# A change to a kernel

A Trainium2 kernel in raw Bass. Each change is traced through the code before it is run; then its result is given, and at the end why.

## The inputs

From the reference program:

~~~python
kernel_name = 'mk_adaln_ffn_d2_seqx_r2_0e5e32'
~~~

The reference program's inputs, by name, type and shape:

~~~text
x: float32 [32, 128, 1024]
itok_B_1_198: int32 [32]
itok_B_0_6: int32 [32]
L0_cond_weights: float32 [200, 128, 128]
L0_ffn_gate_w: float32 [64, 1024]
L0_ffn_wg: float32 [64, 1024, 384]
L0_ffn_wu: float32 [64, 1024, 384]
L0_ffn_wd: float32 [64, 384, 1024]
L1_cond_W: float32 [1024, 1024]
L1_cond_A: float32 [8, 16, 1024]
L1_cond_Bm: float32 [8, 1024, 16]
L1_cond_scalings: float32 [8]
L1_ffn_base_w: float32 [1024, 1024]
L1_ffn_base_b: float32 [1024]
L1_ffn_router_w: float32 [8, 1024]
L1_ffn_router_b: float32 [8]
L1_ffn_lora_A: float32 [8, 1024, 16]
L1_ffn_lora_B: float32 [8, 16, 1024]
~~~

## The kernel

This version passes the check below. Parts that the changes do not touch are left out, as marked.

~~~python
from contextlib import ExitStack
import concourse.bass as bass
from concourse import mybir
F32 = mybir.dt.float32
F32R = mybir.dt.float32r
BF16 = mybir.dt.bfloat16
I32 = mybir.dt.int32
ALU = mybir.AluOpType
ACT = mybir.ActivationFunctionType
AX_X = mybir.AxisListType.X
P = 128
NB = 32
D = 1024
E = 64
I = 384
CAP = 256
TOK = NB * P
NA = 8
R = 16
# ... lines 20 to 24 left out
UN = 1536
NRAW = 4
NHL = 8
NY = 4
NS = 3
# ... lines 30 to 33 left out
        self.eng, self.sem, self.n = eng, sem, 0
# ... lines 35 to 40 left out
def adaln_ffn_kernel(nc, x, cond, adap, w0, gate_w, wg, wu, wd, W, A, Bm, scal,
# ... lines 42 to 45 left out
    yd = nc.dram_tensor("yd", (TOK + 2 * P, D), F32, kind="Internal").ap()
    yd4 = yd.rearrange("t (f s) -> (t f) s", f=4)
# ... lines 48 to 53 left out
    with ExitStack() as ctx:
        def sb(name, shape, dt, stack=None):
            return (stack or ctx).enter_context(nc.sbuf_tensor(name, shape, dt))
        def sem(name):
            return ctx.enter_context(nc.semaphore(name))
        ps = ctx.enter_context(nc.psum_tensor("ps", [P, 8, 512], F32))
        def bank(b, a=0, z=512, p=P):
            return ps[0:p, b, a:z]
        ident = sb("ident", [P, P], F32)
# ... lines 63 to 66 left out
        pf = sb("pf", [P, 1], F32)
        t128 = sb("t128", [P, 2, E], F32)
        rowi = sb("rowi", [P, 2 * E], I32)
        toki = sb("toki", [P, 2 * E], I32)
# ... lines 71 to 78 left out
        raw = sb("raw", [P, NRAW, UN], F32, moe)
        rt0 = ExitStack()
        wall = sb("wall", [P, 16, P], F32, rt0)
        yrow = sb("yrow", [P, NY, D], F32, rt0)
        rt0.close()
        hH = sb("hH", [P, 3, CAP], F32R, moe)
        hL = sb("hL", [P, 3, CAP], F32R, moe)
# ... lines 86 to 90 left out
        gu = sb("gu", [P, 2, CAP], F32, moe)
        sil = sb("sil", [P, CAP], F32, moe)
        prod = sb("prod", [P, CAP], F32, moe)
# ... lines 94 to 100 left out
        wy = sb("wy", [P, NB, E], F32, rt)
        yT = sb("yT", [P, 2, 8, P], F32, rt)
        gT = sb("gT", [P, 8, P], F32, rt)
        gw = raw[0:E, 0, 0:D]
        gwp = raw[0:E, 1, 0:D]
# ... lines 106 to 126 left out
        Xg = sb("Xg", [P, 2, 4, 256], F32, moe)
        XR = sb("XR", [P, 2, 4, 8, 32], F32, moe)
        XX = sb("XX", [P, 2, 8, 2 * CAP], F32R, moe)
# ... lines 130 to 132 left out
        ML = sb("ML", [P, 8, MW], F32R)
# ... lines 134 to 166 left out
        mgL = sb("mgL", [P, P], F32R)
        osb = sb("osb", [P, 3, D], F32)
        d_small, d_bc, d_gw, d_la = sem("d_small"), sem("d_bc"), sem("d_gw"), sem("d_la")
        d_z = sem("d_z")
        d_ad = [sem(f"d_ad{i}") for i in range(2)]
        d_x = [sem(f"d_x{i}") for i in range(4)]
        d_as = [sem(f"d_as{i}") for i in range(4)]
        d_ys = [sem(f"d_ys{i}") for i in range(NY)]
        d_ts = [sem(f"d_ts{i}") for i in range(4)]
        d_wy = sem("d_wy")
        s_lgc = sem("s_lgc")
        d_w = [sem(f"d_w{i}") for i in range(8)]
        WG = [(b, b + 1) for b in range(4)] + [(b, b + 7) for b in range(4, NB, 7)]
        wgroup = {b: g for g, (lo, hi) in enumerate(WG) for b in range(lo, hi)}
        s_pc, s_cst, s_cidx, s_dv, s_zr = sem("s_pc"), sem("s_cst"), sem("s_cidx"), sem("s_dv"), sem("s_zr")
        s_gt, s_gte = sem("s_gt"), sem("s_gte")
        s_Y, s_yr, s_T, s_yT, s_lg = sem("s_Y"), sem("s_yr"), sem("s_T"), sem("s_yT"), sem("s_lg")
        s_z, s_e, s_wy, s_mask, s_cum = sem("s_z"), sem("s_e"), sem("s_wy"), sem("s_mask"), sem("s_cum")
        s_cte, s_cb, s_idx = sem("s_cte"), sem("s_cb"), sem("s_idx")
        d_raw = [sem(f"d_raw{i}") for i in range(NRAW)]
# ... lines 187 to 192 stand in the diff
        d_wg = [sem(f"d_wg{i}") for i in range(2)]
        s_vt, s_vh, s_vl, s_i4, s_gwp = sem("s_vt"), sem("s_vh"), sem("s_vl"), sem("s_i4"), sem("s_gwp")
        d_sc = sem("d_sc")
        d_bw = [sem(f"d_bw{i}") for i in range(5)]
        d_wr = [sem(f"d_wr{i}") for i in range(2)]
        s_bf, s_bh, s_bl, s_wh, s_wl = sem("s_bf"), sem("s_bh"), sem("s_bl"), sem("s_wh"), sem("s_wl")
        s_m, s_mh, s_ml = sem("s_m"), sem("s_mh"), sem("s_ml")
        d_ab, d_bi = sem("d_ab"), sem("d_bi")
        d_x1 = [sem(f"d_x1{i}") for i in range(6)]
        d_xq = [sem(f"d_xq{i}") for i in range(2)]
        s_xr, s_arp = sem("s_xr"), sem("s_arp")
        d_o = [sem(f"d_o{i}") for i in range(3)]
        s_at, s_ath, s_atl, s_lbh, s_lbl = sem("s_at"), sem("s_ath"), sem("s_atl"), sem("s_lbh"), sem("s_lbl")
        s_xh, s_xl = sem("s_xh"), sem("s_xl")
        s_xa, s_xat, s_xah, s_xal = sem("s_xa"), sem("s_xat"), sem("s_xah"), sem("s_xal")
        d_at, d_m8, s_xc, s_k8 = sem("d_at"), sem("d_m8"), sem("s_xc"), sem("s_k8")
        d_ga = [sem(f"d_ga{i}") for i in range(2)]
        d_gm = [sem(f"d_gm{i}") for i in range(2)]
        s_mz, s_xz = sem("s_mz"), sem("s_xz")
        s_mm, s_z2, s_e2, s_mg, s_mt, s_mth, s_mtl = [sem(n) for n in ("s_mm", "s_z2", "s_e2", "s_mg", "s_mt", "s_mth", "s_mtl")]
        s_lo, s_fin, s_pb, s_pad = sem("s_lo"), sem("s_fin"), sem("s_pb"), sem("s_pad")
        units, pos = [], {}
        def stream(kinds, e):
            for k in kinds:
                pos[(k, e)] = len(units)
                units.append((k, e))
        for e in range(E):
            stream(["gA", "uA", "gB", "uB", "dA", "dB"], e)
        def unit_src(n):
            k, e = units[n]
            h = 0 if k[1] == "A" else 1
            if k[0] == "d":
                return wd[e].rearrange("(j p) h -> p j h", p=P)[:, :, h * 512:(h + 1) * 512]
            v = (wg if k[0] == "g" else wu)[e].rearrange("(p k) i -> p k i", k=8)
            return v[:, 4 * h:4 * h + 4, :]
        def unit_dst(n):
            j = 3 if units[n][0][0] == "d" else 4
            return raw[:, n % NRAW, :].rearrange("p (j c) -> p j c", j=j)
        def wait_retired(eng, n):
            k, e = units[n]
            if k[0] == "d":
                eng.wait_ge(s_dn, 4 * (e + 1))
            else:
                eng.wait_ge(s_up, 3 * (e + 1))
        SB = [0, 1, 4, 5]
        def bcast(ap1, n):
            return ap1.rearrange("(a n) -> a n", a=1).to_broadcast([P, n])
        block = ctx.enter_context(nc.Block())
        @block.sync
        def _(eng):
            eng.dma_start(condi[:, :], bcast(cond, NB)).then_inc(d_small, 16)
            eng.dma_start(gw, gate_w).then_inc(d_gw, 16)
            eng.dma_start(adi[:, :], bcast(adap, NB)).then_inc(d_bc, 16)
            for a in range(NA):
                eng.dma_start(scp[R * a:R * a + R, :],
                              scal[a:a + 1].rearrange("(a n) -> a n", a=1).to_broadcast([R, 1])).then_inc(d_bc, 16)
# ... lines 249 to 255 stand in the diff
                        eng.wait_ge(s_Y, 2 * (i - 3))
                        if i % 4 < NS:
                            eng.wait_ge(d_as[i % 4], 16 * (i // 4))
                    eng.dma_start(xt[:, i % 4, :], x_r[i * P:(i + 1) * P, :]).then_inc(d_x[i % 4], 16)
                if i == 20:
                    eng.wait_ge(s_zr, 1)
                    for c in range(2):
                        r0 = TOK + c * P
                        for q in range(4):
                            eng.dma_start(yd[r0:r0 + P, q * 256:(q + 1) * 256], zrow[:, :]).then_inc(d_z, 16)
                            eng.dma_start(acc[r0:r0 + P, q * 256:(q + 1) * 256], zrow[:, 0:256]).then_inc(d_z, 16)
                        eng.dma_start(wdr[r0:r0 + P, :], zrow[:, 0:E]).then_inc(d_z, 16)
                    eng.dma_start(tab[E * NB:E * NB + 1, :], zrow[0:1, 0:P]).then_inc(d_z, 16)
                if i >= 1 and (i - 1) % 4 < NS:
                    j = i - 1
                    eng.wait_ge(d_x[j % 4], 16 * (j // 4 + 1))
                    eng.dma_start(acc[j * P:(j + 1) * P, :], xt[:, j % 4, :]).then_inc(d_as[j % 4], 16)
            rest = [i for i in range(NB) if i % 4 >= NS]
            def fill(n):
                i = rest[n]
                if n >= 2:
                    eng.wait_ge(d_ad[n % 2], 16 * (n // 2))
                eng.dma_start(acc[i * P:(i + 1) * P, :], x_r[i * P:(i + 1) * P, :]).then_inc(d_ad[n % 2], 16)
            for n in range(len(units)):
# ... lines 280 to 285 stand in the diff
                        fill(k)
                if n >= 8 and n - 8 + FILL < len(rest):
                    fill(n - 8 + FILL)
                if n >= 100 and n % 4 == 0 and n < 100 + 4 * NA:
                    e = (n - 100) // 4
                    with nc.allow_non_contiguous_dma(reason="64-byte rows"):
                        eng.dma_start(laR[:, :, e, :],
                                      lora_A[e].rearrange("(q p) r -> p q r", p=P)).then_inc(d_la, 16)
                        eng.dma_start(bmR[:, :, e, :],
                                      Bm[e].rearrange("(q p) r -> p q r", p=P)).then_inc(d_la, 16)
            def load_w(k):
                with nc.allow_non_contiguous_dma(reason="128-byte runs"):
                    for f in range(4):
                        c = f * 256 + 32 * k
                        eng.dma_start(wr(k)[:, :, 32 * f:32 * f + 32],
                                      W.rearrange("(q p) d -> p q d", p=P)[:, :, c:c + 32]).then_inc(d_wr[k % 2], 16)
            def load_b(j):
                if j >= 4:
                    eng.wait_ge(s_bf, 2 * j - 5)
                eng.dma_start(x1[:, SB[j % 4], :], base_w[j * P:(j + 1) * P, :]).then_inc(d_bw[j % 4], 16)
            eng.wait_ge(s_L, len(units) - 2)
# ... lines 307 to 309 left out
            eng.wait_ge(s_L, len(units))
# ... lines 311 to 318 left out
            eng.dma_start(ar, A.rearrange("a r d -> (a r) d")).then_inc(d_ab, 16)
# ... lines 320 to 372 left out
        def _(eng):
            ch = Count(eng, s_pc)
            eng.memset(ident[:, :], 0.0)
            eng.memset(ones[:, :], 1.0)
            ch.link(eng.memset(tri[:, :], 1.0))
            eng.affine_select(out=ident[:, :], in_=ident[:, :], compare_op=ALU.not_equal, fill=1.0,
# ... lines 379 to 381 left out
            eng.iota(pf[:, :], [[0, 1]], base=0, channel_multiplier=1, allow_small_or_imprecise_dtypes=True)
            eng.iota(slot[:, :], [[P, 2]], base=0, channel_multiplier=1, allow_small_or_imprecise_dtypes=True)
            eng.iota(dum[:, :], [[P, 2]], base=TOK, channel_multiplier=1, allow_small_or_imprecise_dtypes=True)
            eng.iota(e32[:, :, :], [[0, 2], [NB, E]], base=0, channel_multiplier=0,
                     allow_small_or_imprecise_dtypes=True).then_inc(s_cst, 1)
            eng.wait_ge(s_cidx, 1)
            for b in range(NB):
                if b >= 16:
                    eng.wait_ge(s_Y, 2 * (b - 15))
                eng.indirect_dma_start(wall[:, b % 16, :], None, w0_r,
                                       bass.IndirectOffsetOnAxis(ap=cidx[:, b:b + 1], axis=0))\
                   .then_inc(d_w[wgroup[b]], 16)
            def gather_tab(e):
                if e == 0:
                    for s in range(4):
                        eng.wait_ge(d_ts[s], 16 * (NB // 4))
                    eng.wait_ge(d_z, 16 * 19)
                    eng.wait_ge(s_idx, 1)
                if e >= 2:
                    eng.wait_ge(s_tok, 2 * (e - 1))
                for c in range(2):
# ... lines 403 to 419 stand in the diff
                                               bass.IndirectOffsetOnAxis(ap=idx4[:, e % 4, i:i + 1], axis=0))\
                           .then_inc(d_xg[c], 16)
            def gather_w(e):
                if e >= 2:
                    eng.wait_ge(s_wc, e - 1)
                else:
                    eng.wait_ge(d_wy, 16 * NB // 4)
                for c in range(2):
                    eng.indirect_dma_start(Wg[:, e % 2, c, :], None, wdr,
                                           bass.IndirectOffsetOnAxis(ap=toki[:, c * E + e:c * E + e + 1], axis=0))\
                       .then_inc(d_wg[e % 2], 16)
            def scatter(e):
                if e >= 1:
                    eng.wait_ge(d_sc, 32 * e)
                else:
                    for s in range(2):
                        eng.wait_ge(d_ad[s], 16 * ((4 - NS) * (NB // 4) // 2))
                for c in range(2):
                    eng.wait_ge(s_out, 4 * e + 2 * c + 2)
                    eng.indirect_dma_start(acc, bass.IndirectOffsetOnAxis(ap=toki[:, c * E + e:c * E + e + 1], axis=0),
# ... lines 440 to 446 stand in the diff
            gather_w(1)
            for e in range(E + 1):
                if e + 3 < E:
                    gather_tab(e + 3)
                if e >= 1:
                    scatter(e - 1)
                if e + 2 < E:
                    gather_x(e + 2)
                    gather_w(e + 2)
            eng.wait_ge(d_sc, 32 * E)
            def gather_a(t):
                if t >= 2:
                    eng.wait_ge(s_xc, t - 1)
                else:
                    eng.wait_ge(d_at, 32)
                eng.indirect_dma_start(ats[:, t % 2, :], None, atd,
                                       bass.IndirectOffsetOnAxis(ap=aidx[:, t:t + 1], axis=0)).then_inc(d_ga[t % 2], 16)
            def gather_m(t):
                if t >= 2:
                    eng.wait_ge(s_k8, t - 1)
                eng.indirect_dma_start(m8[0:3 * R, t % 2, :].bitcast(F32), None, m8d,
                                       bass.IndirectOffsetOnAxis(ap=midx[0:3 * R, t:t + 1], axis=0))\
# ... lines 469 to 486 left out
        def _(eng):
            eng.wait_ge(s_cst, 1)
            eng.wait_ge(s_gwp, 1)
            for k in range(8):
                mm = eng.transpose(bank(4, k * E, (k + 1) * E), gwp[:, k * P:(k + 1) * P], ident[0:E, 0:E])
            mm.then_inc(s_gt, 1)
# ... lines 493 to 501 left out
            def turn(i):
                eng.wait_ge(s_yr, 2 * i + 2)
                for f in range(2):
# ... lines 505 to 507 left out
                    for q in range(4):
                        k = 4 * f + q
                        mm = eng.transpose(bank(2 + f, q * P, (q + 1) * P), yrow[:, i % NY, k * P:(k + 1) * P],
                                           ident[:, :])
                    mm.then_inc(s_T, 1)
            def logits(i):
# ... lines 514 to 517 left out
                    eng.wait_ge(s_lgc, i - 1)
                for k in range(8):
                    mm = eng.matmul(bank(4 + i % 2, 0, E), yT[:, i % 2, k, :], gT[:, k, 0:E], start=(k == 0), stop=(k == 7))
                mm.then_inc(s_lg, 1)
            def counts(i):
                eng.wait_ge(s_mask, 2 * i + 2)
                if i >= 2:
                    eng.wait_ge(s_cte, i - 1)
                b = 6 + i % 2
                eng.matmul(bank(b, 0, P, E), mask[:, i % 4, :], tri[:, :], start=True, stop=(i == 0))
                if i:
                    eng.matmul(bank(b, 0, P, E), macc[:, (i - 1) % 4, :], ones[:, :], start=False, stop=True)
                eng.matmul(bank(b, P, P + E), ones[:, :], macc[:, i % 4, :], start=True, stop=True)\
                   .then_inc(s_cum, 1)
            for i in range(NB + 4):
                if i < NB:
                    condition(i)
                if 1 <= i <= NB:
                    turn(i - 1)
                if 2 <= i <= NB + 1:
# ... lines 538 to 543 stand in the diff
                    n = 3 * e + b
                    if n >= 2:
                        eng.wait_ge(s_gs, n - 1)
                    for g, kind in enumerate("gu"):
                        out = 2 * (n % 2) + g
                        for k in range(8):
                            u = pos[(kind + ("A" if k < 4 else "B"), e)]
                            if b == 0 and k % 4 == 0:
                                eng.wait_ge(s_L, u + 1)
                            s, o = (u + 2) % NHL, (k % 4) * I + b * P
                            wh, wl, xx = HR[:, s, o:o + P], LR[:, s, o:o + P], XX[:, e % 2, k, :]
                            if k == 0:
                                eng.matmul(bank(out), wh, xx, start=True, stop=False)
                                eng.matmul(bank(out, 0, CAP), wl, xx[:, 0:CAP], start=False, stop=False)
                            else:
                                eng.matmul(bank(out, 0, CAP), wl, xx[:, 0:CAP], start=False, stop=False)
                                mm = eng.matmul(bank(out), wh, xx, start=False, stop=(k == 7))
                    mm.then_inc(s_up, 1)
            def down(e):
                eng.wait_ge(s_L, pos[("dB", e)] + 1)
                for j in range(3):
                    eng.wait_ge(s_hl, 3 * e + j + 1)
                    for o in range(4):
                        c, h = divmod(o, 2)
# ... lines 568 to 570 left out
                        for m, (X, Wt) in enumerate([(hH, HR), (hL, HR), (hH, LR)]):
                            mm = eng.matmul(bank(4 + o), X[:, j, c * P:(c + 1) * P], Wt[:, s, j * 512:(j + 1) * 512],
                                            start=(j == 0 and m == 0), stop=(j == 2 and m == 2))
                        if j == 2:
                            mm.then_inc(s_dn, 1)
                        if e == E - 1 and j >= 1:
                            turn_b(8 * (j - 1) + 2 * o)
                            turn_b(8 * (j - 1) + 2 * o + 1)
            def turn_b(n):
                if n == 0:
                    eng.wait_ge(d_bw[4], 16)
                    eng.wait_ge(s_gs, 3 * E)
                    for q in range(8):
                        mm = eng.transpose(bank(0, q * NA, (q + 1) * NA), x1[0:NA, 2, q * P:(q + 1) * P],
                                           ident[0:NA, 0:NA])
                else:
                    j, f = divmod(n - 1, 2)
                    eng.wait_ge(d_bw[j % 4], 16 * (j // 4 + 1))
                    if n >= 4:
                        eng.wait_ge(s_bl, n - 2)
                    for r in range(4):
                        q = 4 * f + r
# ... lines 593 to 598 stand in the diff
            turn_b(16)
            eng.wait_ge(s_bl, 18)
            for j in range(9):
                eng.wait_ge(s_wl, j + 1)
                if j >= 2:
                    eng.wait_ge(s_ml, j - 1)
                if j == 1:
                    eng.wait_ge(s_out, 4 * E)
                if j == 3:
                    eng.wait_ge(s_arp, 1)
                    for f in range(2):
                        for r in range(4):
                            q = 4 * f + r
                            mm = eng.transpose(bank(6 + f, r * P, (r + 1) * P), arp[:, q * P:(q + 1) * P], ident[:, :])
                        mm.then_inc(s_at, 1)
                b0 = 3 * (j % 2)
                for q in range(8):
                    for m, (X, Y) in enumerate([(WH, BH), (WH, BL), (WL, BH)]):
                        for g, (a, z) in enumerate(CG):
                            mm = eng.matmul(bank(b0 + g, 0, z - a), X[:, j % 2, q, :], Y[:, q, a:z],
                                            start=(q == 0 and m == 0), stop=(q == 7 and m == 2))
                mm.then_inc(s_m, 1)
            def turn_a(t):
                eng.wait_ge(s_xa, t + 1)
                eng.transpose(bank(6, 0, P), xas[:, :], ident[:, :]).then_inc(s_xat, 1)
            def adapter(t):
# ... lines 625 to 627 left out
                for g, (a, z) in enumerate(CG):
                    i = o if g == 2 else 0
                    mm = eng.matmul(bank(b0 + g, i, i + z - a), xaS[:, :], m8[:, t % 2, a:z], start=False, stop=True,
                                    skip_group_check=True)
                mm.then_inc(s_k8, 1)
            def turn_m(t):
# ... lines 634 to 636 left out
                eng.transpose(bank(7, 0, P), mg[:, :], ident[:, :]).then_inc(s_mt, 1)
            def lora(t):
# ... lines 639 to 642 left out
                for m, (X, Y) in enumerate([(mgH, lbH), (mgH, lbL), (mgL, lbH)]):
                    for g, (a, z) in enumerate(CG):
                        z = min(z, D)
                        i = o if g == 2 else 0
                        mm = eng.matmul(bank(b0 + g, i, i + z - a), X[:, :], Y[:, a:z], start=False, stop=(m == 2),
                                        skip_group_check=True)
                mm.then_inc(s_lo, 1)
            for t in range(NB):
# ... lines 651 to 657 left out
                for k in range(8):
                    xh, xl = xTH[:, t % 4, k, :], xTL[:, t % 4, k, :]
                    for m, (X, Y) in enumerate([(xh, MH), (xh, ML), (xl, MH)]):
                        for n, a in enumerate((0, 392, c2)):
                            mm = eng.matmul(bank(b0 + n, 0, 392), X, Y[:, k, a:a + 392],
                                            start=(k == 0 and m == 0), stop=(k == 7 and m == 2))
                    if k == 7:
                        mm.then_inc(s_mm, 1)
# ... lines 666 to 678 left out
        def _(eng):
            def evac_y(i):
                if i >= NY:
                    eng.wait_ge(d_ys[i % NY], 16 * (i // NY))
                    eng.wait_ge(s_T, 2 * (i - NY) + 2)
                for h in range(2):
                    eng.wait_ge(s_Y, 2 * i + h + 1)
                    eng.activation(yrow[:, i % NY, :].rearrange("q (f j a) -> q f a j", f=4, j=8)[:, 2 * h:2 * h + 2],
                                   bank(h).rearrange("q (f a j) -> q f a j", f=2, j=8), ACT.Copy).then_inc(s_yr, 1)
            def store_y(i):
                eng.wait_ge(s_yr, 2 * i + 2)
                eng.dma_start(yd[i * P:(i + 1) * P, :], yrow[:, i % NY, :]).then_inc(d_ys[i % NY], 16)
            def copy_l(i):
# ... lines 692 to 694 left out
                eng.activation(lgs[:, i % 4, :], bank(4 + i % 2, 0, E), ACT.Copy).then_inc(s_lgc, 1)
# ... lines 696 to 698 left out
            def copy_c(i):
# ... lines 700 to 703 left out
                eng.activation(ct[:, i % 4, :], bank(6 + i % 2, 0, P, E), ACT.Copy)
                eng.activation(cb[:, i % 4, :], bank(6 + i % 2, P, P + E), ACT.Copy).then_inc(s_cte, 1)
            def store_c(i):
                eng.wait_ge(s_cte, i + 1)
                eng.dma_start(tab_v[i], ct[:, i % 4, :]).then_inc(d_ts[i % 4], 16)
            def store_w(i):
                eng.wait_ge(s_wy, i + 1)
                a = i - 3
                eng.dma_start(wdr[a * P:(i + 1) * P, :].rearrange("(b q) e -> q b e", q=P),
                              wy[:, a:i + 1, :]).then_inc(d_wy, 16)
            for i in range(NB + 8):
                if 3 <= i < NB + 3:
                    copy_l(i - 3)
                if 4 <= i < NB + 4:
                    exps(i - 4)
                if 5 <= i < NB + 5:
                    copy_c(i - 5)
                if i < NB:
                    evac_y(i)
                if 1 <= i <= NB:
                    store_y(i - 1)
                if 6 <= i < NB + 6:
                    store_c(i - 6)
                if i >= 8 and (i - 7) % 4 == 0:
# ... lines 728 to 750 stand in the diff
                               ACT.Copy).then_inc(s_vh, 1)
            def copy_2(n):
                eng.wait_ge(s_up, n + 1)
                if n:
                    eng.wait_ge(s_hp, n)
                b0 = 2 * (n % 2)
                eng.activation(gu[:, :, :], ps[:, b0:b0 + 2, CAP:2 * CAP], ACT.Copy).then_inc(s_c2, 1)
            def silu(n):
                eng.wait_ge(s_gs, n + 1)
                eng.activation(sil[:, :], gu[:, 0, :], ACT.Silu).then_inc(s_sl, 1)
            def high_h(n):
                e, b = divmod(n, 3)
                eng.wait_ge(s_hp, n + 1)
                if e:
                    eng.wait_ge(s_dn, 4 * e)
                eng.activation(hH[:, b, :], prod[:, :], ACT.Copy).then_inc(s_hh, 1)
            def result(e, c, h):
                if e:
                    eng.wait_ge(d_sc, 32 * e)
                eng.wait_ge(s_wc, e + 1)
                eng.wait_ge(s_dn, 4 * e + 2 * c + h + 1)
                eng.activation(ot[:, c, h * 512:(h + 1) * 512], bank(4 + 2 * c + h), ACT.Copy,
                               scale=wcol[:, c * E + e:c * E + e + 1]).then_inc(s_out, 1)
            def high_b(n):
                eng.wait_ge(s_bf, n + 1)
                if n == 0:
                    eng.activation(BH[:, :, D:D + NA], bank(0, 0, 64).rearrange("p (q a) -> p q a", q=8), ACT.Copy)\
                       .then_inc(s_bh, 1)
                else:
                    j, f = divmod(n - 1, 2)
                    eng.activation(BH[:, 4 * f:4 * f + 4, j * P:(j + 1) * P],
# ... lines 782 to 791 stand in the diff
                    spread(e + 2)
                if e >= 1:
                    for o in range(4):
                        result(e - 1, o // 2, o % 2)
                if 1 <= e < E - 1:
                    high_x(e + 1, 0)
                    high_x(e + 1, 1)
                split("dB", e)
                copy_2(3 * e)
                silu(3 * e)
                high_h(3 * e)
                if e + 1 < E:
                    split("gA", e + 1)
                copy_2(3 * e + 1)
                if e == 0:
                    spread(2)
                silu(3 * e + 1)
                high_h(3 * e + 1)
                if e == 0:
                    high_x(1, 0)
                    high_x(1, 1)
                if e + 1 < E:
                    split("uA", e + 1)
# ... lines 815 to 817 left out
                if e + 1 < E:
                    for k in ("gB", "uB", "dA"):
                        split(k, e + 1)
            eng.wait_ge(d_la, 16 * 16)
            eng.activation(BH[:, :, D + NA:NX], laR[:, :, :, :].rearrange("p q a r -> p q (a r)"), ACT.Copy)\
# ... lines 823 to 831 left out
            def high_w(j):
# ... lines 833 to 840 left out
                eng.activation(WH[:, j % 2, :, :], src, ACT.Copy).then_inc(s_wh, 1)
            def high_m(j):
# ... lines 843 to 845 left out
                if k == 8:
                    eng.activation(MH[:, 7, 0:784].rearrange("p (g n) -> p g n", g=2), ps[:, b0:b0 + 2, 0:392], ACT.Copy,
                                   scale=scp[:, 0:1])
                    eng.activation(MH[:, 7, 784:NX], bank(b0 + 2, 0, NX - 784), ACT.Copy, scale=scp[:, 0:1])\
# ... lines 850 to 855 left out
                eng.activation(MH[:, k, 0:784].rearrange("p (g n) -> p g n", g=2), ps[:, b0:b0 + 2, 0:392], ACT.Copy)
                eng.activation(MH[:, k, 784 + R:NX + R], bank(b0 + 2, 0, NX - 784), ACT.Copy).then_inc(s_mh, 1)
            def high_t():
                for f in range(2):
                    eng.wait_ge(s_at, f + 1)
                    eng.activation(MH[:, 6, 0:D].rearrange("p (a k r) -> p k a r", a=NA, k=8)[:, 4 * f:4 * f + 4],
                                   bank(6 + f).rearrange("p (k a r) -> p k a r", k=4, a=NA), ACT.Copy).then_inc(s_ath, 1)
# ... lines 863 to 871 left out
            def high_r(t):
# ... lines 873 to 875 left out
                eng.activation(xTH[:, t % 4, :, :].rearrange("p j (q t) -> p q j t", q=4), xr[:, t % 2, :, :, :],
                               ACT.Copy).then_inc(s_xh, 1)
            def copy_a(t):
# ... lines 879 to 882 left out
                for h, T in enumerate((MH, ML)):
                    mm = eng.activation(T[:, :, c:c + R],
                                        ats[:, t % 2, h * P:(h + 1) * P].rearrange("p (k r) -> p k r", k=8), ACT.Copy)
                mm.then_inc(s_xc, 1)
            def high_a(t):
# ... lines 888 to 890 left out
                eng.activation(xaS[:, :], bank(6, 0, P), ACT.Copy).then_inc(s_xah, 1)
# ... lines 892 to 896 left out
            def high_g(t):
# ... lines 898 to 900 left out
                eng.activation(mgH[:, :], bank(7, 0, P), ACT.Copy).then_inc(s_mth, 1)
# ... lines 902 to 906 left out
            eng.activation(lbH[:, :], lb, ACT.Copy).then_inc(s_lbh, 1)
# ... lines 908 to 922 left out
        def _(eng):
# ... lines 924 to 932 left out
            eng.tensor_scalar(cidx[:, :], condi[:, :], float(P), pf[:, 0:1], ALU.mult, ALU.add).then_inc(s_cidx, 1)
            eng.wait_ge(d_gw, 16)
            for f in range(4):
                mm = eng.tensor_copy(gwp.rearrange("e (f j a) -> e f j a", f=4, j=8)[:, f],
                                     gw.rearrange("e (f a j) -> e f j a", f=4, j=8)[:, f])
            mm.then_inc(s_gwp, 1)
# ... lines 939 to 941 left out
            eng.tensor_scalar(aidx[:, :], adi[:, :], float(P), pf[:, 0:1], ALU.mult, ALU.add)
            eng.tensor_scalar(pq[:, 0:1], pf[:, 0:1], float(R), float(P - R), ALU.is_ge, ALU.mult)
            ch.link(eng.tensor_scalar(pq[:, 1:2], pf[:, 0:1], float(2 * R), float(P - R), ALU.is_ge, ALU.mult))
            ch.link(eng.tensor_tensor(pq[:, 2:3], pq[:, 0:1], pq[:, 1:2], ALU.add))
            ch.link(eng.tensor_tensor(pq[:, 3:4], pq[:, 2:3], pf[:, 0:1], ALU.add))
# ... lines 947 to 956 left out
            def shift(i):
                eng.wait_ge(s_dv, seen["m", i])
                b = i % 4
                eng.tensor_scalar(z8[:, b, :], top8[:, b, :], top8[:, b, 0:1], ZMIN, ALU.subtract, ALU.max)
                eng.tensor_scalar(zz[:, b, :], lgs[:, b, :], top8[:, b, 0:1], ZMIN, ALU.subtract, ALU.max)\
# ... lines 962 to 991 left out
            def tiles(i):
                eng.wait_ge(s_cte, i + 1)
# ... lines 994 to 1008 left out
                    tiles(i - 6)
                if 0 <= a - 1 < NB:
                    weigh(a - 1)
                if 0 <= a < NB:
                    choose(a)
                if 0 <= a - 1 < NB:
                    invert(a - 1)
                if 1 <= i <= NB:
                    evac_t(i - 1, 1)
                if 0 <= a < NB:
                    marks(a)
                if 0 <= a - 1 < NB:
                    share(a - 1)
            eng.wait_ge(s_cb, NB)
            eng.tensor_scalar(t128[:, :, :], tacc[:, :, :], float(P), None, ALU.mult)
            ch.link(eng.tensor_tensor(rowi[:, :].rearrange("p (c e) -> p c e", c=2), tacc[:, :, :], e32[:, :, :],
                                      ALU.add))
            eng.engine_nop().then_inc(s_idx, 1)
            def split(k, e):
                n = pos[(k, e)]
# ... lines 1029 to 1048 stand in the diff
                b0 = 2 * (n % 2)
                eng.wait_ge(s_c2, n + 1)
                eng.tensor_tensor(gu[:, :, :], ps[:, b0:b0 + 2, 0:CAP], gu[:, :, :], ALU.add).then_inc(s_gs, 1)
            def product(n):
                eng.wait_ge(s_sl, n + 1)
                if n:
                    eng.wait_ge(s_hh, n)
                eng.tensor_tensor(prod[:, :], sil[:, :], gu[:, 1, :], ALU.mult).then_inc(s_hp, 1)
            def low_h(n):
                eng.wait_ge(s_hh, n + 1)
                eng.tensor_tensor(hL[:, n % 3, :], prod[:, :], hH[:, n % 3, :].bitcast(F32), ALU.subtract)\
                   .then_inc(s_hl, 1)
            def count(e):
                eng.wait_ge(d_g[e % 2], 32 * (e // 2 + 1))
                for c in range(2):
                    ins = eng.tensor_scalar(Gj[:, c, :], G[:, e % 2, c, :], slot[:, c:c + 1], None,
                                            ALU.is_le, ALU.add, accum_out=cnt[:, c:c + 1])
                    seen["t", e] = ch.mark(ins)
            def token(e):
                eng.wait_ge(s_dv, seen["t", e])
                for c in range(2):
                    n = ch.mark(eng.tensor_scalar(tokf[:, e % 4, c:c + 1], t128[:, c, e:e + 1], cnt[:, c:c + 1],
                                                  dum[:, c:c + 1], ALU.add, ALU.min))
                eng.wait_ge(s_dv, n)
                eng.tensor_copy(toki[:, :].rearrange("p (c e) -> p c e", c=2)[:, :, e], tokf[:, e % 4, :])\
                   .then_inc(s_tok, 2)
            def column(e):
                eng.wait_ge(d_wg[e % 2], 32 * (e // 2 + 1))
                eng.tensor_copy(wcol[:, :].rearrange("p (c e) -> p c e", c=2)[:, :, e], Wg[:, e % 2, :, e])\
                   .then_inc(s_wc, 1)
            split("gA", 0)
# ... lines 1080 to 1094 stand in the diff
                    turn_x(e + 1, 0)
                    turn_x(e + 1, 1)
                    if e + 2 < E:
                        index(e + 2)
                    low_x(e + 1, 0)
                    low_x(e + 1, 1)
                join(3 * e)
                if 1 <= e < E - 1:
                    column(e + 1)
                product(3 * e)
                low_h(3 * e)
                split("dB", e)
                if e == 0:
                    count(2)
                    token(2)
                join(3 * e + 1)
                if 1 <= e < E - 3:
                    count(e + 3)
                product(3 * e + 1)
                if 1 <= e < E - 3:
                    token(e + 3)
                low_h(3 * e + 1)
                if e == 0:
                    index(2)
                    for c in range(2):
                        turn_x(1, c)
                    for c in range(2):
                        low_x(1, c)
# ... lines 1123 to 1125 left out
                if e + 1 < E:
                    split("gA", e + 1)
# ... lines 1128 to 1130 left out
                if e + 1 < E:
                    for k in ("uA", "gB", "uB", "dA"):
                        split(k, e + 1)
            eng.wait_ge(s_up, 3 * E)
            eng.wait_ge(s_bh, 1)
            eng.tensor_tensor(BL[:, :, D + NA:NX], laR[:, :, :, :].rearrange("p q a r -> p q (a r)"),
                              BH[:, :, D + NA:NX].bitcast(F32), ALU.subtract).then_inc(s_bl, 1)
            for n in range(17):
                eng.wait_ge(s_bh, n + 2)
                if n == 0:
                    ins = eng.tensor_tensor(BL[:, :, D:D + NA], bank(0, 0, 64).rearrange("p (q a) -> p q a", q=8),
                                            BH[:, :, D:D + NA].bitcast(F32), ALU.subtract)
                else:
                    j, f = divmod(n - 1, 2)
                    a = (slice(None), slice(4 * f, 4 * f + 4), slice(j * P, (j + 1) * P))
                    ins = eng.tensor_tensor(BL[a], bank(n % 4).rearrange("p (q n) -> p q n", q=4),
                                            BH[a].bitcast(F32), ALU.subtract)
                ins.then_inc(s_bl, 1)
            def low_w(j):
# ... lines 1150 to 1152 left out
                eng.tensor_tensor(WL[:, j % 2, :, :], src, WH[:, j % 2, :, :].bitcast(F32), ALU.subtract)\
# ... lines 1154 to 1158 left out
            def low_m(j):
# ... lines 1160 to 1162 left out
                if k == 8:
                    for g, (a, z) in enumerate(CG):
                        mm = eng.scalar_tensor_tensor(ML[:, 7, a:z], bank(b0 + g, 0, z - a), scp[:, 0:1],
                                                      MH[:, 7, a:z].bitcast(F32), ALU.mult, ALU.subtract)
                    mm.then_inc(s_ml, 1)
                    return
                eng.tensor_tensor(ML[:, k, 0:784].rearrange("p (g n) -> p g n", g=2), ps[:, b0:b0 + 2, 0:392],
                                  MH[:, k, 0:784].rearrange("p (g n) -> p g n", g=2).bitcast(F32), ALU.subtract)
                eng.tensor_tensor(ML[:, k, 784 + R:NX + R], bank(b0 + 2, 0, NX - 784),
                                  MH[:, k, 784 + R:NX + R].bitcast(F32), ALU.subtract).then_inc(s_ml, 1)
            def permute_a():
                eng.wait_ge(d_ab, 32)
                for f in range(4):
                    mm = eng.tensor_copy(arp.rearrange("p (j f i) -> p f j i", f=4, j=8)[:, f],
                                         ar.rearrange("p (f j i) -> p f j i", f=4, j=8)[:, f])
                mm.then_inc(s_arp, 1)
            def low_t():
                for f in range(2):
                    eng.wait_ge(s_ath, f + 1)
                    a = (slice(None), slice(4 * f, 4 * f + 4))
                    eng.tensor_tensor(ML[:, 6, 0:D].rearrange("p (a k r) -> p k a r", a=NA, k=8)[a],
                                      bank(6 + f).rearrange("p (k a r) -> p k a r", k=4, a=NA),
                                      MH[:, 6, 0:D].rearrange("p (a k r) -> p k a r", a=NA, k=8)[a].bitcast(F32),
                                      ALU.subtract).then_inc(s_atl, 1)
# ... lines 1187 to 1201 left out
            def low_r(t):
# ... lines 1203 to 1205 left out
                eng.tensor_tensor(xTL[:, t % 4, :, :].rearrange("p j (q t) -> p q j t", q=4), xr[:, t % 2, :, :, :],
                                  xTH[:, t % 4, :, :].rearrange("p j (q t) -> p q j t", q=4).bitcast(F32),
                                  ALU.subtract).then_inc(s_xl, 1)
# ... lines 1209 to 1217 left out
            def low_a(t):
                eng.wait_ge(s_xah, t + 1)
                eng.tensor_tensor(xaS[2 * R:3 * R, :], ps[2 * R:3 * R, 6, 0:P], xaS[2 * R:3 * R, :].bitcast(F32),
                                  ALU.subtract).then_inc(s_xal, 1)
            def gate_of(t):
# ... lines 1223 to 1231 left out
                ch.link(eng.tensor_scalar(z2[:, 0:NA], lg2[:, :], mx2[:, 0:1], ZMIN, ALU.subtract, ALU.max))
# ... lines 1233 to 1245 left out
            def low_g(t):
                eng.wait_ge(s_mth, t + 1)
                eng.tensor_tensor(mgL[:, :], bank(7, 0, P), mgH[:, :].bitcast(F32), ALU.subtract)\
# ... lines 1249 to 1263 left out
            eng.tensor_tensor(lbL[:, :], lb, lbH[:, :].bitcast(F32), ALU.subtract).then_inc(s_lbl, 1)
# ... lines 1265 to 1300 left out
~~~

## The check

Each version is built for the chip and then run in the instruction-level simulator with its race detector on. The run must end, and the outputs must be finite and agree with the reference within bounds. A version can fail by a data race, a semaphore race, a deadlock, NaN or inf, wrong values, a read of memory that it has not written, or a refusal by the build. The simulator fills memory that was never written with NaN and refuses most reads of bytes that still belong to an earlier tile.

## Change 1, to the kernel above

~~~diff
--- before.py
+++ after.py
@@ -187,6 +187,7 @@
         s_H, s_L, s_up, s_dn = sem("s_H"), sem("s_L"), sem("s_up"), sem("s_dn")
         s_tq, s_f, s_c2, s_gs = sem("s_tq"), sem("s_f"), sem("s_c2"), sem("s_gs")
         s_hh, s_hl = sem("s_hh"), sem("s_hl")
+        s_x0, s_h0 = sem("s_x0"), sem("s_h0")
         s_sl, s_hp, s_out, s_tok, s_wc = sem("s_sl"), sem("s_hp"), sem("s_out"), sem("s_tok"), sem("s_wc")
         d_g = [sem(f"d_g{i}") for i in range(2)]
         d_xg = [sem(f"d_xg{i}") for i in range(2)]
@@ -249,7 +250,16 @@
             def load_unit(n):
                 if n >= NRAW:
                     eng.wait_ge(s_L, n - NRAW + 1)
-                eng.dma_start(unit_dst(n), unit_src(n)).then_inc(d_raw[n % NRAW], 16)
+                if n < NRAW:
+                    k = units[n][0]
+                    v = (wg if k[0] == "g" else wu)[0].rearrange("(f a h j) i -> j h a f i", f=4, a=32, h=2)
+                    f0 = 0 if k[1] == "A" else 2
+                    d = raw[:, n, :].rearrange("p (f h i) -> p h f i", f=2, h=2)
+                    for j in range(4):
+                        for h in range(2):
+                            eng.dma_start(d[32 * j:32 * j + 32, h], v[j, h, :, f0:f0 + 2]).then_inc(d_raw[n], 16)
+                else:
+                    eng.dma_start(unit_dst(n), unit_src(n)).then_inc(d_raw[n % NRAW], 16)
             for i in range(NB + 1):
                 if i < NB:
                     if i >= 4:
@@ -280,6 +290,9 @@
                 if n < NRAW:
                     i = NB - NRAW + n
                     eng.wait_ge(d_ys[i % NY], 16 * (i // NY + 1))
+                if n == NRAW:
+                    eng.wait_ge(d_xg[0], 16)
+                    eng.wait_ge(d_xg[1], 16)
                 load_unit(n)
                 if n == 7:
                     for k in range(FILL):
@@ -403,17 +416,25 @@
                     eng.indirect_dma_start(G[:, e % 2, c, :], None, tab,
                                            bass.IndirectOffsetOnAxis(ap=rowi[:, c * E + e:c * E + e + 1], axis=0))\
                        .then_inc(d_g[e % 2], 16)
+            def gather_rows():
+                for s in range(NY):
+                    eng.wait_ge(d_ys[s], 16 * len(range(s, NB, NY)))
+                eng.wait_ge(s_tok, 2)
+                for c in range(2):
+                    eng.indirect_dma_start(Xg[:, c, :, :].rearrange("p q s -> p (q s)"), None, yd,
+                                           bass.IndirectOffsetOnAxis(ap=toki[:, c * E:c * E + 1], axis=0))\
+                       .then_inc(d_xg[c], 16)
             def gather_x(e):
-                eng.wait_ge(s_i4, e + 1)
-                if e == 0:
+                eng.wait_ge(s_i4, e)
+                if e == 1:
                     eng.wait_ge(d_wy, 16 * NB // 4)
-                    for s in range(NY):
-                        eng.wait_ge(d_ys[s], 16 * len(range(s, NB, NY)))
                     for s in range(NS):
                         eng.wait_ge(d_as[s], 16 * (NB // 4))
                 for c in range(2):
-                    if e:
-                        eng.wait_ge(s_vt, 2 * (e - 1) + c + 1)
+                    if e >= 2:
+                        eng.wait_ge(s_vt, 2 * (e - 2) + c + 1)
+                    else:
+                        eng.wait_ge(s_x0, 2 * c + 2)
                     for q in range(4):
                         i = 2 * q + c
                         eng.indirect_dma_start(Xg[:, c, q, :], None, yd4,
@@ -440,7 +461,7 @@
                                            ot[:, c, :], None, compute_op=ALU.add).then_inc(d_sc, 16)
             gather_tab(0)
             gather_tab(1)
-            gather_x(0)
+            gather_rows()
             gather_tab(2)
             gather_x(1)
             gather_w(0)
@@ -538,6 +559,15 @@
                     logits(i - 2)
                 if i >= 4:
                     counts(i - 4)
+            def turn_0():
+                eng.wait_ge(s_cte, NB)
+                for c in range(2):
+                    v = Xg[:, c, :, :].rearrange("p q s -> p (q s)")
+                    eng.wait_ge(d_xg[c], 16)
+                    for k in range(8):
+                        mm = eng.transpose(bank(4 + 2 * c + k // 4, (k % 4) * P, (k % 4 + 1) * P), v[:, k * P:(k + 1) * P], ident[:, :])
+                        if k % 4 == 3:
+                            mm.then_inc(s_x0, 1)
             def up(e):
                 eng.wait_ge(s_vl, 2 * e + 2)
                 for b in range(3):
@@ -593,6 +623,7 @@
                         mm = eng.transpose(bank(n % 4, r * P, (r + 1) * P), x1[:, SB[j % 4], q * P:(q + 1) * P],
                                            ident[:, :])
                 mm.then_inc(s_bf, 1)
+            turn_0()
             for e in range(E):
                 up(e)
                 down(e)
@@ -728,23 +759,28 @@
                     store_w(i - 8)
             def split(k, e):
                 n = pos[(k, e)]
-                eng.wait_ge(d_raw[n % NRAW], 16 * (n // NRAW + 1))
+                eng.wait_ge(d_raw[n % NRAW], 16 * (n // NRAW + 8))
                 if n >= NHL:
                     wait_retired(eng, n - NHL)
                 eng.activation(HR[:, (n + 2) % NHL, :], raw[:, n % NRAW, :], ACT.Copy).then_inc(s_H, 1)
             def spread(e):
                 eng.wait_ge(s_tok, 2 * e + 2)
-                if e >= 4:
-                    eng.wait_ge(s_i4, e - 3)
+                if e >= 5:
+                    eng.wait_ge(s_i4, e - 4)
                 for q in range(4):
                     eng.activation(tq[0:32, e % 4, q, :], tokf[32 * q:32 * q + 32, e % 4, :], ACT.Copy)\
                        .then_inc(s_tq, 1)
-                eng.wait_ge(s_tq, 4 * e + 4)
+                eng.wait_ge(s_tq, 4 * e)
                 for f in range(1, 4):
                     eng.activation(tq[32 * f:32 * f + 32, e % 4, :, :], tq[0:32, e % 4, :, :], ACT.Copy)\
                        .then_inc(s_f, 1)
+            def high_0(n):
+                eng.wait_ge(s_x0, n + 1)
+                c, g = divmod(n, 2)
+                eng.activation(XX[:, 0, 4 * g:4 * g + 4, c * P:(c + 1) * P],
+                               bank(4 + n).rearrange("p (j t) -> p j t", j=4), ACT.Copy).then_inc(s_h0, 1)
             def high_x(e, c):
-                eng.wait_ge(s_vt, 2 * e + c + 1)
+                eng.wait_ge(s_vt, 2 * (e - 1) + c + 1)
                 if e >= 2:
                     eng.wait_ge(s_up, 3 * (e - 1))
                 eng.activation(XX[:, e % 2, :, c * P:(c + 1) * P].rearrange("p j (q t) -> p q j t", q=4), XR[:, c, :, :, :],
@@ -782,10 +818,10 @@
                                    bank(n % 4).rearrange("p (q n) -> p q n", q=4), ACT.Copy).then_inc(s_bh, 1)
             for k in ("gA", "uA", "gB", "uB"):
                 split(k, 0)
-            spread(0)
+            eng.activation(sil[:, 0:1], pf[:, 0:1], ACT.Silu)
+            for n in range(4):
+                high_0(n)
             spread(1)
-            for c in range(2):
-                high_x(0, c)
             split("dA", 0)
             for e in range(E):
                 if 1 <= e < E - 2:
@@ -1029,20 +1065,28 @@
                 eng.wait_ge(s_H, n + 1)
                 eng.tensor_tensor(LR[:, (n + 2) % NHL, :], raw[:, n % NRAW, :], HR[:, (n + 2) % NHL, :].bitcast(F32),
                                   ALU.subtract).then_inc(s_L, 1)
+            def low_0(n):
+                eng.wait_ge(s_h0, n + 1)
+                c, g = divmod(n, 2)
+                lo, hi = CAP + c * P, c * P
+                mm = eng.tensor_tensor(XX[:, 0, 4 * g:4 * g + 4, lo:lo + P],
+                                       bank(4 + n).rearrange("p (j t) -> p j t", j=4),
+                                       XX[:, 0, 4 * g:4 * g + 4, hi:hi + P].bitcast(F32), ALU.subtract)
+                if g == 1:
+                    mm.then_inc(s_vl, 1)
             def turn_x(e, c):
-                eng.wait_ge(d_xg[c], 64 * (e + 1))
-                if e:
-                    eng.wait_ge(s_vl, 2 * (e - 1) + c + 1)
+                eng.wait_ge(d_xg[c], 64 * e + 16)
+                eng.wait_ge(s_vl, 2 * (e - 1) + c + 1)
                 eng.transpose(XR[:, c, :, :, :].rearrange("p q j t -> p (q j t)"),
                               Xg[:, c, :, :].rearrange("p q s -> p (q s)")).then_inc(s_vt, 1)
             def low_x(e, c):
-                eng.wait_ge(s_vh, 2 * e + c + 1)
+                eng.wait_ge(s_vh, 2 * (e - 1) + c + 1)
                 lo, hi = CAP + c * P, c * P
                 eng.tensor_tensor(XX[:, e % 2, :, lo:lo + P].rearrange("p j (q t) -> p q j t", q=4), XR[:, c, :, :, :],
                                   XX[:, e % 2, :, hi:hi + P].rearrange("p j (q t) -> p q j t", q=4).bitcast(F32),
                                   ALU.subtract).then_inc(s_vl, 1)
             def index(e):
-                eng.wait_ge(s_f, 3 * e + 3)
+                eng.wait_ge(s_f, 3 * e)
                 eng.tensor_scalar(idx4[:, e % 4, :], tq[:, e % 4, :, :].rearrange("p q c -> p (q c)"), 4.0, f4[:, 0:1],
                                   ALU.mult, ALU.add).then_inc(s_i4, 1)
             def join(n):
@@ -1080,15 +1124,13 @@
             split("uA", 0)
             count(0)
             token(0)
-            index(0)
             split("gB", 0)
+            split("uB", 0)
             count(1)
             token(1)
+            for n in range(4):
+                low_0(n)
             index(1)
-            split("uB", 0)
-            for c in range(2):
-                turn_x(0, c)
-                low_x(0, c)
             split("dA", 0)
             for e in range(E):
                 if 1 <= e < E - 1:
~~~

### Trace

1. The diff, in order.
 - It adds semaphores `s_x0` and `s_h0`.
 - Units 0..3 are loaded by eight DMAs each, in a new row order.
 - SP waits for `d_xg` before unit 4.
 - `gather_rows` fills `Xg` for expert 0 from `yd`. `gather_x` starts at e = 1, with `s_i4`, `s_vt` and `d_xg` counts shifted.
 - PE `turn_0` writes banks 4..7.
 - ACT's `split` count gains 7·16. `spread`, `high_x` and `index` shift by one expert, and `high_0` writes `XX` slot 0.
 - A one-column Silu writes `sil`.
 - DVE gains `low_0`, and its prologue is reordered.

2. Do the weight rows match the transposed rows? `evac_y` puts D index 256f+8a+j at position 256f+32j+a. `turn_0` takes positions 128k..128k+127, so k = 2f+h and partition 32j'+a holds D index 256f+8a+4h+j'. The new source `"(f a h j) i"` has index 256f+8a+4h+j. It goes to partitions 32j..32j+31 and sub-block 2f+h of the unit. `f0` is 0 for A units (k 0..3) and 2 for B units (k 4..7). For k=5, f=2 and h=1: partition 33 is j'=1, a=1, D index 525 on both sides. The contraction agrees. Down weights contract over I, so they are unaffected.

3. Shapes of one load: `d[32j:32j+32, h]` is [32, 2, 384], and `v[j, h, :, f0:f0+2]` is [32, 2, 384]. Rows are 1536 contiguous bytes. Four j by two h cover all 128 partitions and all four sub-blocks once.

4. Counts of `d_raw`: units 0..3 give 8·16 = 128, and the wait is 16·(0+8) = 128. Unit 4 gives 144 and waits 16·9. Unit 383 waits 16·(95+8) = 1648, which is 128+95·16. Each reload follows `s_L >= n-3`, so an earlier full count was already consumed. The Trainium skill says only the full count means all data landed; every wait asks for exactly that.

5. Counts of `d_xg[c]`: `gather_rows` gives 16 and each `gather_x(e)` gives 64, so e=1 ends at 80 = 64+16 and e=63 at 4048 = 64·63+16. Could `gather_x(1)` increments meet the wait for 16? They follow `s_x0 >= 2c+2`, which PE reaches only after its own `d_xg[c] >= 16`. Nothing but the first DMA can fill that wait, SP's wait included.

6. Is `Xg` overwritten early? `gather_x(1)` for c=0 needs `s_x0` 2 and for c=1 needs 4, each after all eight transposes of that c. `gather_x(2)` needs `s_vt` 1 and 2, the counts of `turn_x(1, 0)` and `turn_x(1, 1)`. The last, e=63, needs 123 and 124, from `turn_x(62, ...)`. This holds.

7. `s_cte >= 32` comes from `copy_c(31)`, later on ACT's FIFO than `copy_l(31)`. Transposes k=0..3 fill 2 KiB of bank 4, and the increment rides on the fourth. ACT reads bank 4+n after `s_x0 >= n+1`, DVE after `s_h0 >= n+1`, and PE by then writes only later banks. `down(0)` reaches banks 4..7 after `up(0)`, which waited `s_vl >= 2` from `low_0(1)` and `low_0(3)`. Both readers have finished.

8. `XX` slot 0: `high_0(n)` writes c*P..c*P+127 for four k, and `low_0` writes 256+c*P. The four calls cover k 0..7 and columns 0..511. `up(0)` reads only after both `s_vl` increments. For e=1, `low_x` brings `s_vl` to 4 = 2e+2. `high_x(2, c)` overwrites slot 0 after `s_up >= 3`, the end of `up(0)`.

9. Shifted counts: `spread(1)` brings `s_tq` to 4 and `s_f` to 3, and waits 4·1; `index(1)` waits 3 and makes `s_i4` 1, which `gather_x(1)` needs. `spread(5)` waits `s_i4 >= 1`, the reader of slot 1. For e=63, `index` waits 189. `high_x(1, 0)` waits `s_vt` 1, and `low_x(1, 0)` waits `s_vh` 1.

10. Is there a cycle in the prologue? DVE `token(0)` releases `gather_rows`. DVE then reaches `token(1)`, whose `gather_tab(1)` is already issued, and waits for `high_0`. ACT has only four splits in front, and those need units 0..3, loaded without `d_xg`. PE waits `s_cte` 32 and `d_xg`. Then `low_0`, `spread(1)` and `index(1)` follow, and Pool goes on. SP blocks only unit 4 and what follows it on SP; unit 4 is needed by `split("dA", 0)` after these. No cycle appears.

11. The Silu on `sil[:, 0:1]`: `sil` is taken after `rt0.close()`, so it may lie on `wall` or `yrow`. ACT has waited for all four `d_raw` counts, and SP issued those loads after `d_ys[0..3] >= 128`. Stores of `yrow` have therefore landed. `pf` is written before `s_cst`. The later `silu(0)` overwrites the column after `s_gs` 1, which `join(0)` gives after `copy_2(0)`, itself later on ACT than this Silu.

12. The removed waits: `gather_rows` keeps the `d_ys` waits, but no longer waits `d_wy` or `d_as`, which stood before `gather_x(0)`. DRAM first: it reads `yd` only, covered by `d_ys` and by `d_z` in `gather_tab(0)`. `gather_w` has its own `d_wy` wait, and `scatter` follows `gather_x(1)` with `d_as`.

13. SBUF next: does `Xg`, `XX` or a first-used `HR` slot lie on `wy` or `xt`, still read by a store? `wy` is in stack `rt` and `Xg` is declared afterwards in `moe`, so overlap is conceivable. `XR` is still first written after `gather_x(1)`, hence after both waits. For `XX` slot 0 and `Xg` the order after the last `wy` store would be missing. The place of `rt.close()`, of `xt` and of `HR` stands in lines left out, so no overlap is established. This stays the open risk.

14. Weighing: arithmetic, counts, banks and the start-up order all close. The riskiest access is `gather_rows` writing `Xg` without `d_wy`/`d_as`; nothing printed shows an overlap, and for its data source the closing line is `eng.wait_ge(d_ys[s], 16 * len(range(s, NB, NY)))`. The forecast is a pass, with a data race over reused SBUF as the main alternative.

Verdict before the run: it passes the check (chance of passing: 60 in 100).

### Result

The version failed with a data race.

~~~text
RaceCondition: Single-core race (core 0)
WRITE(XX) without proper synchronization with prior op READ(wy) that updates d_wy to 128, but this WRITE only waited on d_wy >= 112. The prior op is SDMA packets on HWDGE queue of Activation (qActDynamicHW) engines 0,1,2,3,4,5,6,7,8,9,10,11,12,13,14,15 (#71 on engine 0).
Prior Instruction I-19981 : ACT DMACopy wait:S[s_wy]>=32 out=[dt.float32@wdr_set+229376:[[64, 128], [8192, 4], [1, 64]]] in=[dt.float32@wy_set+1792:[[2048, 128], [64, 4], [1, 64]]] queue=qActDynamicHW mode=Copy oob_is_err=True cce_op=AluOpType.bypass single_packet=False ant_dge_precooked=True  update:S[d_wy]+=16
Current Instruction I-26235 : DVE TensorTensor wait:S[s_h0]>=1 out=[dt.float32r@XX_set+256:[[8192, 128], [512, 4], [1, 128]]] in=[dt.float32@ps_set+2048:[[4096, 128], [1, 512]], dt.float32@XX_set:[[8192, 128], [512, 4], [1, 128]]] op=AluOpType.subtract 
~~~

## Trying a fix

Step 13 found this. Its missing order is the message's: `low_0(0)` writes `XX` while the last `store_w` (block 28, `wy` offset 28·64 = 1792) is unfinished. Eight stores make 128; 112 counts seven. `gather_rows` must take the `d_wy` and `d_as` waits before releasing PE.

~~~diff
--- before.py
+++ after.py
@@ -418,4 +418,7 @@
                        .then_inc(d_g[e % 2], 16)
             def gather_rows():
+                eng.wait_ge(d_wy, 16 * NB // 4)
+                for s in range(NS):
+                    eng.wait_ge(d_as[s], 16 * (NB // 4))
                 for s in range(NY):
                     eng.wait_ge(d_ys[s], 16 * len(range(s, NB, NY)))
@@ -427,8 +430,4 @@
             def gather_x(e):
                 eng.wait_ge(s_i4, e)
-                if e == 1:
-                    eng.wait_ge(d_wy, 16 * NB // 4)
-                    for s in range(NS):
-                        eng.wait_ge(d_as[s], 16 * (NB // 4))
                 for c in range(2):
                     if e >= 2:
~~~

Pool now passes `d_wy >= 128` and the three `d_as` waits before `gather_rows`, so `d_xg`, `s_x0` and `s_h0` carry that order to `Xg`, both halves of `XX` and the later `HR` slot. The stores need nothing from this gather, so no cycle arises, and `gather_x(1)` follows on Pool. A second overlap in left-out allocations is the remaining risk; a pass is the likelier outcome. Chance of passing: 85 in 100.

The patched version passed the check.

The run confirms that the patched version passes the check; it was not run on a chip. The patch cures the fault and keeps the row gather. It gives up any overlap of that gather with the last `wy` and `xt` stores. The cause says `gather_rows` "must take the `d_wy` and `d_as` waits", but only the first is shown to be needed: no message names `d_as`, and no run tested its move alone.

## Why change 1 failed

The rule comes from the Trainium skill's DMA page: only the full completion count shows that a DMA has finished, and issuing it from ACT orders no compute after it. Before the change, `gather_x(0)` took the full `d_wy` wait, and `turn_x(0, c)`, `high_x(0, c)` and `low_x(0, c)` all followed its data. A chip could be harmed: a late read of `wy` would put `XX` bits into `wdr`, the expert weights (not run).

The trace in hindsight. Steps 13 and 14 went wrong. Step 12 noticed that `gather_rows` no longer waits `d_wy`, and what it says of the DRAM data holds: "it reads `yd` only". Step 13 turned to SBUF, saw the missing order and left it open with "no overlap is established"; step 14 treated an unproved overlap as grounds for a pass.

The printed code gave the clue. The old `gather_x(0)` read `yd4`, whose source never depends on `wdr`, and `gather_w` has its own `d_wy` wait for e = 0 and 1. So the `d_wy` wait before `gather_x(0)` had no DRAM purpose there, which pointed to a guard on reused SBUF. The declarations fit: `wy` is on stack `rt`, while `Xg`, `XR` and `XX` are declared later on `moe`, and `rt0.close()` shows the same reuse pattern. The place where `rt` is closed is not printed, so the declarations only suggest the overlap; the message establishes it for `wy` and `XX`.

Step 14 said that the start-up order closes, which is false while nothing orders the last read of `wy` before the write of `XX`, and named the data race only as the alternative. The recounts of `d_raw`, `d_xg`, `s_vt`, `s_f` and `s_i4` in steps 4, 5, 6 and 9 hold.

To carry over. When a change routes the first use of a buffer around a block of waits, ask of each wait what it protects. A wait that the moved read does not need for its data may guard the reuse of memory, or a later access. Where it guards reuse, it must be ordered before each new first write to the reused bytes.
